# A change to a kernel

A Trainium2 kernel in raw Bass. Each change is traced through the code before it is run; then its result is given, and at the end why.

## The inputs

The reference program's inputs, by name, type and shape:

~~~text
x: float32 [64, 32, 512]
ctx_1024: float32 [64, 257, 512]
L0_xattn_ln_gamma: float32 [512]
L0_xattn_ln_beta: float32 [512]
L0_xattn_w_q: float32 [512, 1024]
L0_xattn_w_kv: float32 [512, 2048]
L0_xattn_w_out: float32 [1024, 512]
L0_xattn_b_out: float32 [512]
L0_xattn_gate: float32 [1]
L0_attn_W_Q: float32 [512, 512]
L0_attn_W_K: float32 [512, 512]
L0_attn_W_V: float32 [512, 512]
L0_ffn_w_gate: int32 [1536, 512]
L0_ffn_w_up: int32 [1536, 512]
L0_ffn_w_down: int32 [512, 1536]
~~~

## The kernel

This version passes the check below. Parts that the changes do not touch are left out, as marked.

~~~python
from contextlib import ExitStack
from dataclasses import dataclass
import concourse.bass as bass
from concourse import mybir
ALU = mybir.AluOpType
ACT = mybir.ActivationFunctionType
F32 = mybir.dt.float32
F32R = mybir.dt.float32r
AX_X = mybir.AxisListType.X
P = 128
EPS = 1e-5
class Count:
    def __init__(self, sem, per, credit=0):
        self.sem, self.per, self.credit = sem, per, credit
    def at(self, turn, n):
        first = turn if isinstance(turn, int) else turn.min_val
        assert first * self.per + self.credit + n > 0
        return turn * self.per + (self.credit + n)
class Chain:
    def __init__(self, eng, sem, turn, per, before=0):
        self.eng, self.sem, self.turn, self.per, self.n = eng, sem, turn, per, before
# ... lines 22 to 25 left out
class Scope:
    def __init__(self, nc, ctx, name):
        self.nc, self.ctx, self.name = nc, ctx, name
    def sb(self, name, shape, dt=F32):
        return self.ctx.enter_context(self.nc.sbuf_tensor(f"{self.name}_{name}", shape, dt, align_bytes=64))
    def pair(self, name, shape):
        return self.sb(name + "_hi", shape, F32R), self.sb(name + "_lo", shape, F32R)
    def psum(self):
        return self.ctx.enter_context(self.nc.psum_tensor(f"{self.name}_ps", [P, 8, 512], F32))
    def sem(self, name):
        return self.ctx.enter_context(self.nc.semaphore(f"{self.name}_{name}"))
    def count(self, name, per, credit=0):
        return Count(self.sem(name), per, credit)
def f32(ap):
    return ap.bitcast(F32)
# ... lines 41 to 44 left out
class WeightSplit:
    RING = 6
    def __init__(self, s, pieces, width, dt=F32, scale=1.0):
        self.pieces, self.scale = pieces, scale
# ... lines 49 to 56 left out
    def round(self, act, numbers):
        for n in numbers:
            act.wait_ge(self.loaded[n % self.RING], 16 * (n // self.RING + 1))
            act.activation(self.pieces[n][1], self.raw[n % self.RING][:, :], ACT.Copy, scale=self.scale)\
                .then_inc(self.hi_done, 1)
    def split(self, dve, numbers):
        for n in numbers:
            dve.wait_ge(self.loaded[n % self.RING], 16 * (n // self.RING + 1))
            dve.wait_ge(self.hi_done, n + 1)
            dve.scalar_tensor_tensor(self.pieces[n][2], self.raw[n % self.RING][:, :], self.scale,
# ... lines 67 to 72 left out
    chain.step(ins)
    dve.memset(shifted[:, 0:tiles], EPS)
    for i in range(tiles):
        ins = dve.bn_aggr(moments[:, i, :], stats[:, i, :])
    chain.step(ins)
    dve.tensor_tensor(shifted[:, 0:tiles], shifted[:, 0:tiles], moments[:, 0:tiles, 1], ALU.add)\
        .then_inc(asked.sem, 1)
def norm_scale(dve, dst, src, moments, rstd, tiles):
    for i in range(tiles):
# ... lines 82 to 88 stand in the diff
    N = TT * P
    TURNS = tokens // N
    with ExitStack() as ctx:
        s = Scope(nc, ctx, "q")
        w = s.pair("wq", [P, DC * inner])
        wsrc = wq.rearrange("(c p) n -> c p n", p=P)
        pieces = []
        for h in range(inner // dim):
            for c in range(DC):
                a = c * inner + h * dim
                pieces.append((wsrc[c, :, h * dim:(h + 1) * dim], w[0][:, a:a + dim], w[1][:, a:a + dim]))
        weights = WeightSplit(s, pieces, dim)
        wt = [t[:, :].rearrange("p (c n) -> p c n", c=DC) for t in w]
        xin, xn, xn2 = s.sb("xin", [P, TT, dim]), s.sb("xn", [P, TT, dim]), s.sb("xn2", [P, TT, dim])
        stats, moments = s.sb("stats", [P, TT, 6]), s.sb("moments", [P, TT, 2])
        shifted, rstd, power = s.sb("shifted", [P, TT]), s.sb("rstd", [P, TT]), s.sb("power", [P, TT])
        ident = s.sb("ident", [P, P])
        g, b = s.sb("gamma", [P, DC]), s.sb("beta", [P, DC])
        affine = s.sb("affine", [P, DC, N])
        xT = [s.pair(f"xT{i}", [P, DC, N]) for i in range(2)]
# ... lines 109 to 116 stand in the diff
        var_ready, rstd_done, power_set = s.count("var_ready", 2), s.count("rstd_done", 2), s.sem("power_set")
        turned, affine_done = s.count("turned", DC), s.count("affine_done", DC, 0)
        xhi_done, xlo_done = s.count("xhi_done", DC), s.count("xlo_done", DC)
        q_ready, q_done = s.count("q_ready", PAIRS), s.count("q_done", PAIRS)
        block = ctx.enter_context(nc.Block())
        @block.sync
        def _(sp):
            def load(tokens_of):
                sp.dma_start(xin[:, :, :], x[tokens_of, :].rearrange("(i p) d -> p i d", p=P))\
                    .then_inc(x_loaded.sem, 16)
            for i in range(TT):
                sp.dma_start(xin[:, i, :], x[i * P:(i + 1) * P, :]).then_inc(x_first[i], 16)
            sp.sem_inc(x_loaded.sem, 16)
            sp.dma_start(ident[:, :], identity).then_inc(once, 16)
            sp.dma_start(g[:, :], gamma).then_inc(once, 16)
            sp.dma_start(b[:, :], beta).then_inc(once, 16)
# ... lines 133 to 135 left out
            sp.dma_start(ahead.wk[:, :, :], ahead.wk_src).then_inc(early, 16)
            sp.dma_start(ahead.w_v[:, :, :], ahead.wv_src).then_inc(early, 16)
            sp.dma_start(ahead.raw_T[:, :, :], ahead.T_src).then_inc(early, 16)
            sp.dma_start(ahead.raw_n[:, :, :], ahead.n_src).then_inc(early, 16)
# ... lines 140 to 142 left out
            for done in q_stored:
                sp.wait_ge(done.sem, done.at(0, 16))
            sp.dma_start(ahead.q[:, :, :], q_dram[:, :, 0:P]).then_inc(early, 16)
# ... lines 146 to 164 left out
        def _(dve):
            def normalise(t, chain):
                if t > 0:
                    dve.wait_ge(x_loaded.sem, x_loaded.at(t, 16))
# ... lines 169 to 175 left out
            def split_x(t):
                if t == 0:
                    dve.wait_ge(once, 48)
# ... lines 179 to 190 left out
        def _(act):
            for done in q_stored:
                act.sem_inc(done.sem, 16)
            weights.round(act, range(len(pieces)))
            def high_x(t):
                for c in range(DC):
                    act.wait_ge(affine_done.sem, affine_done.at(t, c + 1))
                    act.activation(xT[t % 2][0][:, c, :], affine[:, c, :], ACT.Copy).then_inc(xhi_done.sem, 1)
            high_x(0)
            for t in range(TURNS):
                def store(m):
                    act.wait_ge(q_done.sem, q_done.at(t, 2 * m + 2))
                    act.dma_start(q_dram[:, 2 * m:2 * m + 2, t * N:t * N + N], q[:, 2 * m:2 * m + 2, :])\
                        .then_inc(q_stored[m].sem, 16)
                for j in range(PAIRS):
                    act.wait_ge(q_ready.sem, q_ready.at(t, j + 1))
                    if j % 2 == 0:
                        act.wait_ge(q_stored[j // 2].sem, q_stored[j // 2].at(t, 0))
                    act.activation(q[:, j, :], ps[:, 4 + j % 4, :], ACT.Copy, scale=scale).then_inc(q_done.sem, 1)
                    if j % 2 == 0 and j > 0:
                        store(j // 2 - 1)
# ... lines 212 to 219 stand in the diff
                pe.wait_ge(normed.sem, normed.at(t, 1))
                for c in range(DC):
                    if t > 0:
                        pe.wait_ge(affine_done.sem, affine_done.at(t - 1, c + 1))
                    for i in range(TT):
                        mm = pe.transpose(ps[:, c, i * P:(i + 1) * P], xn2[:, i, c * P:(c + 1) * P], ident[:, :])
                    mm.then_inc(turned.sem, 1)
            pe.wait_ge(once, 48)
            turn_x(0)
            for t in range(TURNS):
                for j in range(PAIRS):
                    if t > 0 or j >= 4:
                        pe.wait_ge(q_done.sem, q_done.at(t, j - 3))
                    if j == 5 and t + 1 < TURNS:
                        turn_x(t + 1)
                    for c in range(DC):
                        if t == 0 and j % 4 == 0:
                            pe.wait_ge(weights.lo_done, j + c + 1)
                        if j == 0:
                            pe.wait_ge(xlo_done.sem, xlo_done.at(t, c + 1))
# ... lines 240 to 246 stand in the diff
    tokens = q_dram.shape[2]
# ... lines 248 to 253 stand in the diff
    TILES = heads // HT
    BLOCKS = KT * P // SQ
    HE = inner // heads
    assert SK == KT * P + 1 and TILES == 4 and DC == 4 and KT == 2 and 2 * HE == P
    s = Scope(nc, ctx, "x")
    wk, w_v, q, raw_n, raw_T = ahead.wk, ahead.w_v, ahead.q, ahead.raw_n, ahead.raw_T
    fold = hw.fold
    mix = s.sb("mix", [P, DC, GB, heads * SQ])
    cn = [s.pair(f"cn{i}", [P, KT, dim]) for i in range(2)]
    cT = hw.cT
    prob = s.sb("prob", [P, TILES, SKE])
    pT = [s.pair(f"pT{i}", [P, KT, heads * SQ]) for i in range(2)]
    last_p = s.sb("last_p", [P, TILES, GB, SQ])
    last_v = s.sb("last_v", [P, inner])
    last_z, last_t = s.sb("last_z", [P, TILES, SQ]), s.sb("last_t", [P, TILES, SQ])
    own = s.sb("own", [P, GB])
    o = s.pair("o", [P, PAIRS // 2, P])
    blocks = s.sb("blocks", [P, BLOCKS, TILES, SQ])
    prob_T = s.sb("prob_T", [P, KT, heads * SQ])
    negmax, total, share = s.sb("negmax", [P, TILES]), s.sb("total", [P, TILES]), s.sb("share", [P, TILES])
    S_BANK, M_BANK = (0, 1, 2, 5), (6, 7)
    O_BANK = (6, 7)
# ... lines 276 to 282 stand in the diff
    nlo_done, Tlo_done = s.count("nlo_done", GB), s.count("Tlo_done", GB)
    fold_ready = s.count("fold_ready", PAIRS)
    fold_hi, fold_lo = s.count("fold_hi", 2 * PAIRS), s.count("fold_lo", 2 * PAIRS)
    scores_ready = s.count("scores_ready", GB * TILES)
    max_done, exp_done = s.count("max_done", GB * TILES), s.count("exp_done", GB * TILES)
    share_done, probs_ready = s.count("share_done", GB * TILES), s.count("probs_ready", GB * TILES)
    last_ready, last_turned = s.count("last_ready", GB), s.count("last_turned", 1)
    turned = s.count("turned", GB * TILES)
    moved = s.count("moved", 16 * HT * GB)
# ... lines 292 to 297 left out
    l_loaded, v_ready, v_copied, v_stored = s.sem("l_loaded"), s.sem("v_ready"), s.sem("v_copied"), s.sem("v_stored")
    all_last, lT = mix[0:B, 0, 0:2, :], mix[:, 1, 0, 0:DC * B].rearrange("p (c b) -> p c b", c=DC)
    slots = [wk[:, j, :] for j in range(PAIRS)]
    slots += [a[:, :, :].rearrange("p j n -> p (j n)")[:, h * dim:(h + 1) * dim] for a in (q, raw_T) for h in range(2)]
    RING, PIECES = len(slots), len(hw.pieces)
    w_loaded = [s.sem(f"w_loaded{i}") for i in range(RING)]
    w_hi_done, w_lo_done = s.sem("w_hi_done"), [s.sem("w_lo_pool"), s.sem("w_lo_dve")]
    def w_low(eng, numbers):
        for n in numbers:
            eng.wait_ge(w_hi_done, n + 1)
            eng.tensor_tensor(hw.pieces[n][2], slots[n % RING], f32(hw.pieces[n][1]), ALU.subtract)\
                .then_inc(w_lo_done[n % 2], 1)
# ... lines 310 to 315 stand in the diff
        def load_T(t, b):
            sp.dma_start(raw_T[:, :, :], ctx_T[t * GB + b].rearrange("(c p) k -> p c k", p=P)).then_inc(T_loaded.sem, 16)
        def load_n(t, b):
            sp.dma_start(raw_n[:, :, :], ahead.by_blocks(ctx_nat[t * GB + b, 0:KT * P, :]))\
                .then_inc(n_loaded.sem, 16)
        def exchange(t, b):
            sp.wait_ge(turned.sem, turned.at(t, (b + 1) * TILES))
            for g in range(HT):
                sp.dma_start(prob_T[:, :, g * P:(g + 1) * P],
                             blocks[g * SQ:(g + 1) * SQ, :, :, :].rearrange("p (m k) i n -> p m k (i n)", k=KT))\
                    .then_inc(moved.sem, 16)
        def load_q(t, ahead):
            sp.dma_start(q[:, :, :], q_dram[:, :, bass.ds((t + ahead) * P, P)]).then_inc(q_loaded.sem, 16)
        def load_v(t):
            sp.wait_ge(o_ready.sem, o_ready.at(t, 0))
            for g in range(HT):
                dst = last_v[g * SQ:g * SQ + GB, :].rearrange("b (i g e) -> b i g e", g=HT, e=HE)[:, :, g, :]
                src = v_dram[bass.ds(t * GB, GB), :].rearrange("b (i g e) -> b i g e", g=HT, e=HE)[:, :, g, :]
                sp.dma_start(dst, src).then_inc(v_loaded.sem, 16)
        def store_out(t, m):
            sp.wait_ge(o_lo_done.sem, o_lo_done.at(t, m + 1))
            for dst, src in zip((o_hi, o_lo), o):
                sp.dma_start(dst[4 * m:4 * m + 4, :, bass.ds(t * P, P)].rearrange("j p n -> p j n"), f32(src[:, :, :]))\
                    .then_inc(o_stored.sem, 16)
        def load_w(numbers):
            for n in numbers:
                if n == 0:
                    sp.wait_ge(fold_ready.sem, fold_ready.at(TURNS - 1, PAIRS))
                if n == PAIRS + 2:
# ... lines 345 to 347 left out
                sp.dma_start(slots[n % RING], hw.pieces[n][0]).then_inc(w_loaded[n % RING], 16)
        def turn(t, more):
            load_v(t)
            if more:
                sp.wait_ge(fold_ready.sem, fold_ready.at(t, PAIRS))
# ... lines 353 to 359 left out
            else:
                load_w(range(PAIRS // 2 + 1))
# ... lines 362 to 364 left out
            if not more:
                load_w(range(PAIRS // 2 + 1, PAIRS + 2))
# ... lines 367 to 373 left out
            if not more:
                load_w(range(PAIRS + 2, RING))
                first_loads(0)
                load_w(range(RING, RING + 4))
                first_loads(1)
            store_out(t, 0)
            if more:
                exchange(t, GB)
                sp.wait_ge(nlo_done.sem, nlo_done.at(t, GB + 1))
                load_n(t, GB + 1)
                sp.wait_ge(Tlo_done.sem, Tlo_done.at(t, GB + 3))
                load_T(t, GB + 3)
# ... lines 386 to 397 stand in the diff
            load_T(0, b + 1)
        exchange(0, 0)
        sp.wait_ge(nlo_done.sem, nlo_done.at(0, 1))
# ... lines 401 to 406 stand in the diff
        turn(TURNS - 1, False)
    def gpsimd(pool, first_bias):
        def low_T(t, b):
            pool.wait_ge(Thi_done.sem, Thi_done.at(t, b + 1))
            pool.tensor_tensor(cT[b % 2][1][:, :, 0:SK], raw_T[:, :, :], f32(cT[b % 2][0][:, :, 0:SK]),
                               ALU.subtract).then_inc(Tlo_done.sem, 1)
        def low_n(t, b):
            pool.wait_ge(nhi_done.sem, nhi_done.at(t, b + 1))
            pool.tensor_tensor(cn[b % 2][1][:, :, :], raw_n[:, :, :], f32(cn[b % 2][0][:, :, :]),
                               ALU.subtract).then_inc(nlo_done.sem, 1)
        def normalise(t, b):
            for i in range(TILES):
                pool.wait_ge(share_done.sem, share_done.at(t, b * TILES + i + 1))
# ... lines 420 to 424 left out
        def turn(t, more):
# ... lines 426 to 438 left out
            else:
                pool.wait_ge(scores_ready.sem, scores_ready.at(t, GB * TILES))
# ... lines 441 to 446 left out
        last.then_inc(cleared, 1)
        low_T(0, 0)
        low_T(0, 1)
        normalise(0, 0)
        low_n(0, 0)
        low_T(0, 2)
        with pool.Fori(0, TURNS - 1) as t:
            turn(t, True)
# ... lines 455 to 472 stand in the diff
                                   start=c == 0, stop=c == DC - 1)
                mm.then_inc(v_ready, 1)
        def score_tile(b, i):
            for c in range(DC):
                mm = three(pe, ps[:, S_BANK[i], 0:SKE], [a[:, c, b, i * P:(i + 1) * P] for a in fold],
# ... lines 478 to 484 stand in the diff
        def scores(t, b):
            pe.wait_ge(Tlo_done.sem, Tlo_done.at(t, b + 1))
            for i in range(TILES):
                pe.wait_ge(exp_done.sem, exp_done.at(t, (b - 1) * TILES + i + 1))
                score_tile(b, i)
# ... lines 490 to 495 stand in the diff
                pe.wait_ge(o_lo_done.sem, o_lo_done.at(t, 0))
            for k in range(KT):
                if c == 0:
                    pe.wait_ge(pT_lo.sem, pT_lo.at(t, b * KT + k + 1))
                mm = three(pe, ps[:, M_BANK[c % 2], :], [a[:, k, c * P:(c + 1) * P] for a in cn[b % 2]],
                           [a[:, k, :] for a in pT[b % 2]], k == 0, k == KT - 1)
            mm.then_inc(mixed.sem, 1)
        def out_half(t, m):
            for j in range(4 * m, 4 * m + 4):
# ... lines 505 to 512 left out
                if j == 0:
                    pe.wait_ge(v_loaded.sem, v_loaded.at(t, 16 * HT))
                    pe.wait_ge(last_kept.sem, last_kept.at(t, 1))
                for h in range(2):
                    n = 2 * j + h
                    mm = pe.matmul(out[h], last_v[:, n * HE:(n + 1) * HE],
                                   last_p[:, n // HT, :, :].rearrange("p b q -> p (b q)"), start=False, stop=True)
            mm.then_inc(o_ready.sem, 1)
        def turn(t, more):
# ... lines 522 to 528 left out
            if more:
                pe.wait_ge(exp_done.sem, exp_done.at(t, GB * TILES))
# ... lines 531 to 537 left out
            for c in range(DC):
                mix_chunk(t, 3, c)
            out_half(t, 0)
            if more:
                fold_pair(t, 1, 6)
                fold_pair(t, 1, 7)
                for i in range(TILES):
                    first_scores(t, 1, i)
            out_half(t, 1)
# ... lines 547 to 559 stand in the diff
    def vector(dve, first_bias):
        def row_max(t, b, i):
            dve.wait_ge(scores_ready.sem, scores_ready.at(t, b * TILES + i + 1))
            dve.tensor_reduce(negmax[:, i:i + 1], ps[:, S_BANK[i], 0:SK], AX_X, ALU.max, negate=True)\
                .then_inc(max_done.sem, 1)
        def invert(t, b, i):
            dve.wait_ge(exp_done.sem, exp_done.at(t, b * TILES + i + 1))
            dve.reciprocal(share[:, i:i + 1], total[:, i:i + 1]).then_inc(share_done.sem, 1)
        def turn_tiles(t, b, tiles):
            for i in tiles:
                dve.wait_ge(probs_ready.sem, probs_ready.at(t, b * TILES + i + 1))
                dve.transpose(blocks[:, :, i, :], prob[:, i, 0:KT * P].rearrange("p (k n) -> p k n", n=SQ))\
                    .then_inc(turned.sem, 1)
        def first_softmax(t, b):
            for i in range(TILES):
# ... lines 575 to 579 left out
            invert(t, b, TILES - 1)
            turn_tiles(t, b, (2, 3))
        def split_probs(t, b):
            for k in range(KT):
                dve.wait_ge(pT_hi.sem, pT_hi.at(t, b * KT + k + 1))
                dve.tensor_tensor(pT[b % 2][1][:, k, :], prob_T[:, k, :], f32(pT[b % 2][0][:, k, :]), ALU.subtract)\
                    .then_inc(pT_lo.sem, 1)
        def keep_mix(t, b, c):
            dve.wait_ge(mixed.sem, mixed.at(t, b * DC + c + 1))
            dve.tensor_copy(mix[:, c, b, :], ps[:, M_BANK[c % 2], :]).then_inc(mix_kept.sem, 1)
        def low_fold(t, ahead, j):
            for h in range(2):
# ... lines 592 to 598 stand in the diff
            dve.transpose(last_t[:, :, :], last_z[:, :, :]).then_inc(last_turned.sem, 1)
            dve.wait_ge(last_turned.sem, last_turned.at(t, 1))
            dve.wait_ge(o_ready.sem, o_ready.at(t, 0))
            dve.tensor_tensor(last_p[:, :, :, :],
                              last_t[:, :, :].rearrange("p i (b q) -> p i b q", b=1).to_broadcast([P, TILES, GB, SQ]),
                              own[:, :].rearrange("p (i b q) -> p i b q", i=1, q=1).to_broadcast([P, TILES, GB, SQ]),
                              ALU.mult).then_inc(last_kept.sem, 1)
        def low_out(t, m):
            dve.wait_ge(o_hi_done.sem, o_hi_done.at(t, m + 1))
            dve.tensor_tensor(o[1][:, :, :], ps[:, O_BANK[m], :].rearrange("p (j n) -> p j n", n=P),
                              f32(o[0][:, :, :]), ALU.subtract).then_inc(o_lo_done.sem, 1)
        def turn(t, more):
            row_max(t, 1, 0)
            row_max(t, 1, 1)
            split_probs(t, 0)
            invert(t, 1, 0)
            row_max(t, 1, 2)
            invert(t, 1, 1)
# ... lines 617 to 622 stand in the diff
            turn_tiles(t, 1, (1, 2, 3))
            keep_mix(t, 0, 2)
            keep_mix(t, 0, 3)
            row_max(t, 2, 0)
            row_max(t, 2, 1)
            invert(t, 2, 0)
            split_probs(t, 1)
            row_max(t, 2, 2)
            invert(t, 2, 1)
# ... lines 632 to 650 left out
            turn_tiles(t, 3, range(TILES))
# ... lines 652 to 672 left out
            low_out(t, 0)
            if more:
                low_fold(t, 1, 6)
                low_fold(t, 1, 7)
                first_softmax(t, GB)
            else:
                w_low(dve, range(9, 15, 2))
            low_out(t, 1)
            if not more:
# ... lines 682 to 692 stand in the diff
    def scalar(act, first_tanh):
        def high_T(t, b):
            act.wait_ge(T_loaded.sem, T_loaded.at(t, 16 * (b + 1)))
            if b >= 2:
                act.wait_ge(scores_ready.sem, scores_ready.at(t, (b - 1) * TILES))
            act.activation(cT[b % 2][0][:, :, 0:SK], raw_T[:, :, :], ACT.Copy).then_inc(Thi_done.sem, 1)
        def high_n(t, b):
            act.wait_ge(n_loaded.sem, n_loaded.at(t, 16 * (b + 1)))
            if b >= 2:
                act.wait_ge(mixed.sem, mixed.at(t, (b - 1) * DC))
            act.activation(cn[b % 2][0][:, :, :], raw_n[:, :, :], ACT.Copy).then_inc(nhi_done.sem, 1)
        def exps(t, b, tiles):
            for i in tiles:
                act.wait_ge(max_done.sem, max_done.at(t, b * TILES + i + 1))
                if b > 0:
                    act.wait_ge(turned.sem, turned.at(t, (b - 1) * TILES + i + 1))
                    if i == 0:
                        act.wait_ge(last_ready.sem, last_ready.at(t, b))
                act.activation(prob[:, i, 0:SK], ps[:, S_BANK[i], 0:SK], ACT.Exp,
                               bias=negmax[:, i:i + 1], accum_out=total[:, i:i + 1]).then_inc(exp_done.sem, 1)
        def high_probs(t, b):
            if b >= 2:
                act.wait_ge(mixed.sem, mixed.at(t, (b - 1) * DC))
            act.wait_ge(moved.sem, moved.at(t, 16 * HT * (b + 1)))
            for k in range(KT):
                act.activation(pT[b % 2][0][:, k, :], prob_T[:, k, :], ACT.Copy).then_inc(pT_hi.sem, 1)
        def high_fold(t, ahead, j):
# ... lines 720 to 726 stand in the diff
                act.wait_ge(w_loaded[n % RING], 16 * (n // RING + 1))
                if n == 0:
                    act.wait_ge(scores_ready.sem, scores_ready.at(TURNS - 1, GB * TILES))
                act.activation(hw.pieces[n][1], slots[n % RING], ACT.Copy).then_inc(w_hi_done, 1)
        def high_out(t, m):
            act.wait_ge(o_ready.sem, o_ready.at(t, m + 1))
            act.wait_ge(o_stored.sem, o_stored.at(t, 32 * m))
            act.activation(o[0][:, :, :], ps[:, O_BANK[m], :].rearrange("p (j n) -> p j n", n=P), ACT.Copy)\
                .then_inc(o_hi_done.sem, 1)
        def turn(t, more):
            exps(t, 1, (0,))
            high_probs(t, 0)
            exps(t, 1, (1, 2, 3))
            high_n(t, 1)
            high_T(t, 3)
            exps(t, 2, (0, 1))
            high_probs(t, 1)
            exps(t, 2, (2, 3))
            high_n(t, 2)
            exps(t, 3, range(TILES))
            if more:
                high_T(t, 4)
            high_probs(t, 2)
            high_n(t, 3)
            if more:
                for j in range(3):
                    high_fold(t, 1, j)
            high_probs(t, 3)
            if more:
                for j in range(3, 6):
                    high_fold(t, 1, j)
                high_T(t, 5)
# ... lines 759 to 761 left out
            if more:
                high_fold(t, 1, 6)
                high_fold(t, 1, 7)
                exps(t, GB, range(TILES))
                high_n(t, GB)
                high_T(t, GB + 2)
            else:
                w_high(range(RING, 16))
                first_tanh()
            high_out(t, 1)
            if not more:
# ... lines 773 to 789 stand in the diff
    def late_weights(dve):
        w_low(dve, range(17, PIECES, 2))
    return Programs(sync=sync, gpsimd=gpsimd, tensor=tensor, vector=vector, scalar=scalar), \
        AfterCross(mixed=mixed, turned=turned, last_ready=last_ready, o_stored=o_stored, w_lo_done=w_lo_done,
                   late_weights=late_weights, last=TURNS - 1, batches=GB)
class Ahead:
    def __init__(self, nc, ctx, ctx_nat, ctx_T, wkT, wv, turn):
        s = Scope(nc, ctx, "e")
        B, SK, dim = ctx_nat.shape
        inner = wv.shape[1]
        DC, PAIRS, KT = dim // P, inner // P, SK // P
        self.start = aligned(nc.sbuf_base)
        self.wk, self.wk_src = s.sb("wk", [P, PAIRS, dim]), wkT.rearrange("(j p) d -> p j d", p=P)
        self.w_v, self.wv_src = s.sb("wv", [P, DC, inner]), wv.rearrange("(c p) n -> p c n", p=P)
        self.raw_T, self.T_src = s.sb("raw_T", [P, DC, SK]), ctx_T[0].rearrange("(c p) k -> p c k", p=P)
        self.raw_n = s.sb("raw_n", [P, KT, dim])
        self.n_src = self.by_blocks(ctx_nat[0, 0:KT * P, :])
        self.q = s.sb("q", [P, PAIRS, turn])
# ... lines 808 to 810 left out
class HeadWeights:
    def __init__(self, nc, ctx, out_w, wqkv, pairs, group, keys):
        dim = out_w.shape[1]
        per = dim // P
        s = Scope(nc, ctx, "w")
# ... lines 816 to 825 left out
        self.pieces = [(src, hi, lo) for src, (hi, lo) in zip(pieces, places)]
# ... lines 827 to 833 left out
        self.nc, self.name, self.at = nc, name, aligned(start)
# ... lines 835 to 839 left out
        self.at = aligned(self.at + size)
# ... lines 841 to 843 left out
def heads_and_mlp(nc, ctx, ps, ident, start, cross, ahead, hw, x, bias, gate, o_hi, o_lo, x2, identity, same_token, wg, wu, wd, out, scale):
    tokens, dim = x.shape
    PAIRS, DC, TT = o_hi.shape[0], dim // P, 4
    TURNS = tokens // (TT * P)
# ... lines 848 to 851 left out
    s = Scope(nc, ctx, "a")
    wo, w3 = hw.wo, hw.w3
# ... lines 854 to 864 left out
    oT = [None, area.pair("oT1", [P, PAIRS, P])]
# ... lines 866 to 871 left out
    oT[0] = area.pair("oT0", [P, PAIRS, P])
# ... lines 873 to 884 left out
    on_ahead, on_space = Area(nc, "f", ahead.start), [Area(nc, "f" + n, o) for n, o in zip(("hi", "lo"), hw.start)]
    on_turned = Area(nc, "ft", hw.turned_start)
    w_g, w_u = [on_ahead.pair("wg0", [P, DC, dim])], [on_ahead.pair("wu0", [P, DC, dim])]
    raw = [on_ahead.sb(f"raw{i}", [P, dim], mybir.dt.int32) for i in range(6)]
    assert on_ahead.at <= hw.start[0]
# ... lines 890 to 911 left out
    for n, count in enumerate((2, 4, HC - 6)):
# ... lines 913 to 917 left out
    Y, Q, XT, K, OUT, V, VT, DOTS = 0, 0, 1, 2, 2, 3, 3, 4
    once, power_set, tanh_done, bias_done = s.sem("once"), s.sem("power_set"), s.sem("tanh_done"), s.sem("bias_done")
# ... lines 920 to 937 left out
    m = Scope(nc, ctx, "f")
# ... lines 939 to 941 left out
    m_x_loaded, y_loaded = m.count("x_loaded", 16), m.count("y_loaded", 16)
# ... lines 943 to 951 left out
    M_XT, GATE, UP = 4, 4, 5
# ... lines 953 to 964 left out
    def first_loads(sp, part):
        c, last = cross, cross.last
# ... lines 967 to 972 left out
        if part == 1:
            sp.wait_ge(c.mixed.sem, c.mixed.at(last, c.mixed.per))
            for dst, src in ((mask[:, :], same_token), (gated_bias[:, :], bias.partition_broadcast(P)),
                             (gate_b[:, :], gate.partition_broadcast(P))):
                sp.dma_start(dst, src).then_inc(once, 16)
    def load(sp, t, i):
        n = t * (TT * P) + i * P
        for dst, src in zip(oT[i % 2], (o_hi, o_lo)):
# ... lines 981 to 983 left out
    def sync(sp):
        def step(t, i):
            if tile_of(t, i) == 10:
                for done in x2_stored:
                    sp.wait_ge(done.sem, done.at(1, 0))
                load_rows(m_xn, 0, m_x_loaded)
            if there(t, i + 2) and i >= 0:
                sp.wait_ge(y_ready.sem, y_ready.at(t, i + 1))
                sp.wait_ge(x1_done.sem, x1_done.at(t, i + 1))
                if tile_of(t, i) == 0:
                    sp.wait_ge(cross.o_stored.sem, cross.o_stored.at(cross.last + 1, 0))
# ... lines 995 to 1003 left out
        def load_w(numbers):
            for n in numbers:
                if n == 0:
                    for done in cross.w_lo_done:
                        sp.wait_ge(done, len(hw.pieces) // 2)
# ... lines 1009 to 1015 left out
        def load_rows(dst, of_turn, done):
            sp.dma_start(dst[:, :, :], x2[bass.ds(of_turn * N, N), :].rearrange("(i p) d -> p i d", p=P))\
                .then_inc(done.sem, 16)
        def turn(t, more):
            sp.wait_ge(stored.sem, stored.at(t, 0))
            load_rows(y, t, y_loaded)
            if tile_of(t, 0) == 0:
                load_w(range(FIRST + RING, len(pieces)))
                for done in x2_stored:
                    sp.wait_ge(done.sem, done.at(TURNS, 0))
# ... lines 1026 to 1046 left out
    def gpsimd(pool):
# ... lines 1048 to 1070 left out
        pool.sem_inc(x2_done.sem, 4)
        for done in x2_stored:
            pool.sem_inc(done.sem, 16)
# ... lines 1074 to 1079 left out
    def tensor(pe):
        def project(t, i, k, bank, done):
            for c in range(DC):
                mm = three(pe, ps[:, bank, :], [a[:, c * P:(c + 1) * P] for a in xT],
                           [a[c] for a in w3[k]], c == 0, c == DC - 1)
            mm.then_inc(done.sem, 1)
        def step(t, i):
            if tile_of(t, i) == 0:
                add_out(t, 1, DOTS)
            if there(t, i):
                pe.wait_ge(normed.sem, normed.at(t, i + 1))
                for c in range(DC):
                    mm = pe.transpose(ps[:, XT, c * P:(c + 1) * P], xn[:, 0, c * P:(c + 1) * P], ident[:, :])
                mm.then_inc(x_turned.sem, 1)
# ... lines 1094 to 1126 left out
        def weights_done(pieces):
            for done in cross.w_lo_done:
                pe.wait_ge(done, pieces // 2)
        def add_out(t, i, bank):
            pe.wait_ge(in_loaded[i % 2].sem, in_loaded[i % 2].at(t, 48 * (i // 2 + 1)))
            for j in range(PAIRS):
                mm = three(pe, ps[:, bank, :], [a[:, j, :] for a in oT[i % 2]], [a[j] for a in wo], j == 0, j == PAIRS - 1)
            mm.then_inc(y_ready.sem, 1)
        def turn_v(t, i):
            pe.wait_ge(vT_done.sem, vT_done.at(t, i))
            for u in range(G):
                mm = pe.transpose(ps[:, VT, u * P:(u + 1) * P], vT[:, u * P:(u + 1) * P], ident[:, :])
            mm.then_inc(v_turned.sem, 1)
        def products(t, i, bank):
            pe.wait_ge(qT_done.sem, qT_done.at(t, i))
            pe.wait_ge(kT_done.sem, kT_done.at(t, i))
            for u in range(G):
                for r in range(R):
                    g = slice(r * HD, (r + 1) * HD)
                    mm = pe.matmul(ps[:, bank + r, u * P:(u + 1) * P], kT[g, u * P:(u + 1) * P],
                                   qT[g, u * P:(u + 1) * P], start=True, stop=True)
                    if u == G - 1:
                        mm.then_inc(dots_ready.sem, 1)
        def weighted(t, i):
            pe.wait_ge(masked.sem, masked.at(t, R * i))
            pe.wait_ge(rows_done.sem, rows_done.at(t, i))
            for u in range(G):
                for r in range(R):
                    to = ps[r * HD:(r + 1) * HD, OUT, :].rearrange("p (h g t) -> p h g t", g=G, t=GT)
                    mm = pe.matmul(to[:, :, u, :], v_rows[:, u, r, :], weights[:, r, u * P:(u + 1) * P],
                                   start=True, stop=True)
            mm.then_inc(out_ready.sem, 1)
        def turn_rows(of_turn, c, bank):
# ... lines 1160 to 1163 left out
            for i in range(TT):
                mm = pe.transpose(ps[:, bank, i * P:(i + 1) * P], m_xn[:, i, c * P:(c + 1) * P], ident[:, :])
            mm.then_inc(m_turned.sem, 1)
        def first(t):
            return isinstance(t, int) and t == 0
        def gate_up(t, k, half):
# ... lines 1170 to 1175 left out
            w, bank, done = ((w_g, GATE, gate_ready), (w_u, UP, up_ready))[half]
            n, col = k // PER, slice(k % PER * P, k % PER * P + P)
            for c in range(DC):
                if k == 0 and half == 0:
                    pe.wait_ge(m_xlo.sem, m_xlo.at(t, c + 1))
                mm = three(pe, ps[:, bank + 2 * (k % 2), :], [a[:, c, col] for a in w[n]],
                           [a[:, c, :] for a in m_xT], c == 0, c == DC - 1)
            mm.then_inc(done.sem, 1)
        def down(t, k):
# ... lines 1185 to 1189 left out
            for i in range(TT):
                mm = three(pe, ps[:, i, :], [a[:, i * P:(i + 1) * P] for a in h[k % 2]],
                           [a[:, :] for a in w_d[k]], k == 0, k == HC - 1)
                if k == HC - 1:
                    mm.then_inc(sum_ready.sem, 1)
            if k < HC - 1:
                mm.then_inc(down_done.sem, 1)
# ... lines 1197 to 1222 left out
        weights_done(PAIRS)
# ... lines 1224 to 1228 left out
    def first_tanh(act):
        act.wait_ge(once, 48)
        act.activation(tanh_b[:, :], gate_b[:, :], ACT.Tanh).then_inc(tanh_done, 1)
    def scalar(act):
        def step(t, i):
            if there(t, i):
                act.wait_ge(x_turned.sem, x_turned.at(t, i + 1))
                act.activation(xT[0][:, :], ps[:, XT, :], ACT.Copy).then_inc(xhi_done.sem, 1)
# ... lines 1237 to 1244 left out
            if there(t, i):
                for src, shift, done in ((ks, k_shift, k_exp), (qs, q_shift, q_exp)):
                    act.wait_ge(shift.sem, shift.at(t, i + 1))
                    act.activation(src[:, :], src[:, :], ACT.Exp).then_inc(done.sem, 1)
                    if tile_of(t, i) == LAST:
                        high_rows(0, 2 if src is ks else 3, XT)
        def keep_v(t, i):
            act.wait_ge(v_turned.sem, v_turned.at(t, i))
            act.activation(v_rows[:, :, :, :], ps[:, VT, :].rearrange("p (g r e) -> p g r e", g=G, r=R), ACT.Copy)\
                .then_inc(rows_done.sem, 1)
        def first_high(numbers):
            for n in numbers:
                scaled = raw[n % RING][:, :].bitcast(F32)
                act.wait_ge(w_loaded[n % RING], 16 * (n // RING + 1))
                act.activation(scaled, raw[n % RING][:, :], ACT.Copy, scale=scale).then_inc(first_scaled, 1)
                act.wait_ge(first_scaled, n + 1)
                act.activation(pieces[n][1], scaled, ACT.Copy).then_inc(first_hi, 1)
        def high_w(numbers):
            for n in numbers:
                act.wait_ge(w_loaded[n % RING], 16 * (n // RING + 1))
                act.activation(pieces[n][1], raw[n % RING][:, :], ACT.Copy, scale=scale).then_inc(w_hi, 1)
        def high_rows(of_turn, c, bank):
            act.wait_ge(m_turned.sem, m_turned.at(of_turn, c + 1))
            act.activation(m_xT[0][:, c, :], ps[:, bank, :], ACT.Copy).then_inc(m_xhi.sem, 1)
        def turn(t, more):
            for k in range(HC):
# ... lines 1271 to 1279 left out
                act.activation(h[k % 2][0][:, :], h32[:, :], ACT.Copy).then_inc(hhi_done.sem, 1)
                if tile_of(t, 0) == 0:
                    high_w(LATER.get(k, ()))
# ... lines 1283 to 1285 left out
        act.sem_inc(rows_done.sem, 1)
        act.sem_inc(stored.sem, 16)
# ... lines 1288 to 1292 left out
    def first_bias(dve):
        dve.wait_ge(once, 48)
        dve.wait_ge(tanh_done, 1)
        dve.tensor_scalar(gated_bias[:, :], gated_bias[:, :], tanh_b[:, 0:1], None, ALU.mult).then_inc(bias_done, 1)
    def vector(dve):
# ... lines 1298 to 1329 left out
        def step(t, i, chain):
# ... lines 1331 to 1352 left out
            if there(t, i + 1):
                dve.wait_ge(rstd_done.sem, rstd_done.at(t, n + 1))
                norm_scale(dve, xn, src, moments, rstd, 1).then_inc(normed.sem, 1)
                if tile_of(t, n) == 0:
                    cross.late_weights(dve)
# ... lines 1358 to 1409 left out
        def low_w(numbers):
            for n in numbers:
                dve.wait_ge(w_hi, n - FIRST + 1)
                dve.scalar_tensor_tensor(pieces[n][2], raw[n % RING][:, :], scale, f32(pieces[n][1]), ALU.mult,
                                         ALU.subtract).then_inc(w_lo, 1)
        def turn(t, more, chain, heads):
            for k in range(HC):
# ... lines 1417 to 1425 left out
                if heads and k == 0:
                    normalise(TURNS - 1, TT - 1, heads)
# ... lines 1428 to 1430 left out
                if heads and k == 1:
# ... lines 1432 to 1435 left out
                if heads and k == 0:
# ... lines 1437 to 1440 left out
                if heads:
                    low_w(LATER.get(k, ()))
# ... lines 1443 to 1449 left out
        dve.sem_inc(o_done.sem, 2)
        dve.sem_inc(y_done.sem, 1)
# ... lines 1452 to 1489 left out
def build(nc, x, ctx_nat, ctx_T, last_T, gamma, beta, wq, wkT, wv, w_out, b_out, gate, aq, ak, av, wg, wu, wd,
          identity, same_token, out):
    tokens, dim = x.shape
    inner = wq.shape[1]
    B = ctx_nat.shape[0]
    def scratch(name, shape, dt=F32):
        return nc.dram_tensor(name, shape, dt, kind="Internal").ap()
    q_dram = scratch("q", [P, inner // P, tokens])
    o_hi, o_lo = (scratch(n, [inner // P, P, tokens]) for n in ("o_hi", "o_lo"))
    v_dram = scratch("v", [B, inner])
    x2 = scratch("x2", [tokens, dim])
# ... lines 1501 to 1512 stand in the diff
            wg, wu, wd, out, 1.0 / 127.0)
        block = ctx.enter_context(nc.Block())
        @block.sync
        def _(sp):
            cross.sync(sp, lambda part: first_loads(sp, part))
            late.sync(sp)
        @block.gpsimd
        def _(pool):
            cross.gpsimd(pool, lambda: first_rows(pool))
            late.gpsimd(pool)
        @block.tensor
        def _(pe):
            cross.tensor(pe)
            late.tensor(pe)
        @block.vector
        def _(dve):
            cross.vector(dve, lambda: first_bias(dve))
            late.vector(dve)
        @block.scalar
        def _(act):
            cross.scalar(act, lambda: first_tanh(act))
            late.scalar(act)
def kernel(**inputs):
# ... lines 1536 to 1539 left out
    B, SQ, dim = a["x"].shape
    inner = a["L0_xattn_w_q"].shape[1]
    ctx = a["ctx_1024"]
    w_kv = a["L0_xattn_w_kv"]
    heads = 16
    laid = {
        "x": a["x"].reshape(B * SQ, dim),
        "ctx_nat": ctx,
        "ctx_T": ctx.transpose(0, 2, 1),
        "last_T": ctx[:, -1, :].T,
        "gamma": a["L0_xattn_ln_gamma"].reshape(-1, P).T,
        "beta": a["L0_xattn_ln_beta"].reshape(-1, P).T,
        "wq": a["L0_xattn_w_q"],
        "wkT": w_kv[:, :inner].T,
        "wv": w_kv[:, inner:],
# ... lines 1555 to 1563 left out
        "identity": np.eye(P, dtype=np.float32),
        "same_token": np.kron(np.ones((heads, heads), np.float32), np.eye(P // heads, dtype=np.float32)),
# ... lines 1566 to 1570 left out
    out = nc.dram_tensor("out", [B * SQ, dim], F32, kind="ExternalOutput").ap()
    build(nc, out=out, **aps)
    r = run_bass_kernel_spmd(nc, [laid], core_ids=[0])
    return r.results[0]["out"].reshape(B, SQ, dim)
~~~

## The check

Each version is built for the chip and then run in the instruction-level simulator with its race detector on. The run must end, and the outputs must be finite and agree with the reference within bounds. A version can fail by a data race, a semaphore race, a deadlock, NaN or inf, wrong values, a read of memory that it has not written, or a refusal by the build. The simulator fills memory that was never written with NaN and refuses most reads of bytes that still belong to an earlier tile.

## Change 1, to the kernel above

~~~diff
--- before.py
+++ after.py
@@ -82,7 +82,7 @@
         ins = dve.tensor_scalar(dst[:, i, :], src[:, i, :], moments[:, i, 0:1], rstd[:, i:i + 1],
                                 ALU.subtract, ALU.mult)
     return ins
-def project_queries(nc, ahead, x, gamma, beta, wq, q_dram, identity, scale):
+def project_queries(nc, ahead, q_stored, x, gamma, beta, wq, q_dram, identity, scale):
     tokens, dim = x.shape
     inner = wq.shape[1]
     DC, PAIRS, TT = dim // P, inner // P, 4
@@ -109,8 +109,7 @@
         q = s.sb("q", [P, PAIRS, N])
         ps = s.psum()
         x_first = [s.sem(f"x_first{i}") for i in range(TT)]
-        once, x_loaded, q_stored = s.sem("once"), s.count("x_loaded", 16), [s.count(f"q_stored{m}", 16, 16)
-                                                                               for m in range(PAIRS // 2)]
+        once, x_loaded = s.sem("once"), s.count("x_loaded", 16)
         normed, early = s.count("normed", 1), s.sem("early")
         DVE_STEPS, SCALED = 5, 3
         dve_chain = s.sem("dve_chain")
@@ -212,8 +211,6 @@
                     if j == 5 and t + 1 < TURNS:
                         high_x(t + 1)
                 store(PAIRS // 2 - 1)
-            for done in q_stored:
-                act.wait_ge(done.sem, 16 * TURNS + 16)
         @block.tensor
         def _(pe):
             def turn_x(t):
@@ -240,7 +237,7 @@
                         mm = three(pe, ps[:, 4 + j % 4, :], [a[:, c, j * P:(j + 1) * P] for a in wt],
                                    [a[:, c, :] for a in xT[t % 2]], c == 0, c == DC - 1)
                     mm.then_inc(q_ready.sem, 1)
-def cross_attention(nc, ctx, ps, ident, hw, ahead, ctx_nat, ctx_T, last_T, q_dram, v_dram, o_hi, o_lo, identity, heads):
+def cross_attention(nc, ctx, ps, ident, hw, ahead, q_stored, ctx_nat, ctx_T, last_T, q_dram, v_dram, o_hi, o_lo, identity, heads):
     B, SK, dim = ctx_nat.shape
     inner = v_dram.shape[1]
     DC, PAIRS = dim // P, inner // P
@@ -248,6 +245,7 @@
     SQ = tokens // B
     GB = P // SQ
     TURNS = B // GB
+    Q_TURNS = tokens // (4 * P)
     KT = SK // P
     SKE = SK + 1
     HT = P // SQ
@@ -276,7 +274,9 @@
     A, B2, C = (0, 1), (2, 5), (3, 4)
     FOLD_BANK = (A, B2, C, A, B2, C, C, B2)
     FOLD_AFTER = {3: 2, 4: 4, 5: 6, 6: 12, 7: 10}
-    once, cleared = s.sem("once"), s.sem("cleared")
+    FIRST_FOLD_BANK = (A, B2, C, M_BANK, A, B2, C, M_BANK)
+    FIRST_FOLD_AFTER = {4: 2, 5: 4, 6: 6, 7: 8}
+    ident_loaded, own_loaded, cleared = s.sem("ident_loaded"), s.sem("own_loaded"), s.sem("cleared")
     q_loaded, v_loaded = s.count("q_loaded", 16), s.count("v_loaded", 16 * HT)
     n_loaded, T_loaded = s.count("n_loaded", 16 * GB), s.count("T_loaded", 16 * GB)
     nhi_done, Thi_done = s.count("nhi_done", GB), s.count("Thi_done", GB)
@@ -310,6 +310,10 @@
     def place(h):
         at = h % HT * TILES + h // HT
         return slice(at * SQ, (at + 1) * SQ)
+    def fold_order(ahead, j):
+        if ahead:
+            return FOLD_BANK[j], FOLD_AFTER.get(j, 0)
+        return FIRST_FOLD_BANK[j], FIRST_FOLD_AFTER.get(j, 0)
     def of_head(a, h):
         return a[:, :, :, h * SQ:(h + 1) * SQ].rearrange("p c b n -> p (c b) n")
     def sync(sp, first_loads):
@@ -386,12 +390,12 @@
             else:
                 load_w(range(RING + 4, PIECES))
             store_out(t, 1)
-        sp.dma_start(ident[:, :], identity).then_inc(once, 16)
+        for done in (q_loaded, T_loaded, n_loaded):
+            sp.sem_inc(done.sem, 16)
+        sp.dma_start(ident[:, :], identity).then_inc(ident_loaded, 16)
         sp.dma_start(lT, last_T.rearrange("(c p) b -> p c b", p=P)).then_inc(l_loaded, 16)
-        for done in (T_loaded, q_loaded, n_loaded):
-            sp.sem_inc(done.sem, 16)
         for g in range(HT):
-            sp.dma_start(own[g * SQ:(g + 1) * SQ, :], identity[0:SQ, 0:GB]).then_inc(once, 16)
+            sp.dma_start(own[g * SQ:(g + 1) * SQ, :], identity[0:SQ, 0:GB]).then_inc(own_loaded, 16)
         sp.wait_ge(cleared, 1)
         for b in range(2):
             sp.wait_ge(Tlo_done.sem, Tlo_done.at(0, b + 1))
@@ -401,6 +405,8 @@
         load_n(0, 1)
         sp.wait_ge(Tlo_done.sem, Tlo_done.at(0, 3))
         load_T(0, 3)
+        for done in q_stored:
+            sp.wait_ge(done.sem, done.at(Q_TURNS, 0))
         sp.wait_ge(v_stored, 16)
         with sp.Fori(0, TURNS - 1) as t:
             turn(t, True)
@@ -455,18 +461,20 @@
         turn(TURNS - 1, False)
     def tensor(pe):
         def fold_pair(t, ahead, j):
+            banks, after = fold_order(ahead, j)
             if j == 0:
                 pe.wait_ge(q_loaded.sem, q_loaded.at(t, 16 * (ahead + 1)))
-            if j in FOLD_AFTER:
-                pe.wait_ge(fold_lo.sem, fold_lo.at(t, 2 * PAIRS * ahead + FOLD_AFTER[j]))
+            if after:
+                pe.wait_ge(fold_lo.sem, fold_lo.at(t, 2 * PAIRS * ahead + after))
             for c in range(DC):
                 for h in range(2):
                     r = slice(h * HE, (h + 1) * HE)
-                    mm = pe.matmul(ps[:, FOLD_BANK[j][h], c * P:(c + 1) * P], wk[r, j, c * P:(c + 1) * P],
+                    mm = pe.matmul(ps[:, banks[h], c * P:(c + 1) * P], wk[r, j, c * P:(c + 1) * P],
                                    q[r, j, :], start=True, stop=True)
             mm.then_inc(fold_ready.sem, 1)
         def last_values():
             pe.wait_ge(l_loaded, 16)
+            pe.wait_ge(fold_lo.sem, fold_lo.at(0, 2 * PAIRS))
             for h in range(2):
                 for c in range(DC):
                     mm = pe.matmul(ps[0:B, M_BANK[h], :], lT[:, c, :], w_v[:, c, h * 512:(h + 1) * 512],
@@ -478,7 +486,7 @@
                            [a[:, c, :] for a in cT[b % 2]], c == 0, c == DC - 1)
             mm.then_inc(scores_ready.sem, 1)
         def first_scores(t, ahead, i):
-            pe.wait_ge(fold_lo.sem, fold_lo.at(t, 2 * PAIRS * ahead + (8, 8, 16, 16)[i]))
+            pe.wait_ge(fold_lo.sem, fold_lo.at(t, 2 * PAIRS * ahead + ((8, 8, 16, 16) if ahead else (10, 10, 12, 16))[i]))
             if i == 0:
                 pe.wait_ge(Tlo_done.sem, Tlo_done.at(t, GB * ahead + 1))
             score_tile(0, i)
@@ -490,6 +498,8 @@
         def mix_chunk(t, b, c):
             if c == 0:
                 pe.wait_ge(nlo_done.sem, nlo_done.at(t, b + 1))
+            if b == 0 and c == 0:
+                pe.wait_ge(v_copied, 1)
             if b > 0 or c >= 2:
                 pe.wait_ge(mix_kept.sem, mix_kept.at(t, b * DC + c - 1))
             else:
@@ -547,13 +557,11 @@
         pe.sem_inc(o_ready.sem, 2)
         for j in range(PAIRS):
             fold_pair(0, 0, j)
-            if j == 2:
-                last_values()
-        pe.wait_ge(once, 16)
+        pe.wait_ge(ident_loaded, 16)
         pe.wait_ge(cleared, 1)
         for i in range(TILES):
             first_scores(0, 0, i)
-        pe.wait_ge(v_copied, 1)
+        last_values()
         with pe.Fori(0, TURNS - 1) as t:
             turn(t, True)
         turn(TURNS - 1, False)
@@ -592,7 +600,7 @@
                 n = 2 * j + h
                 dve.wait_ge(fold_hi.sem, fold_hi.at(t, 2 * PAIRS * ahead + n + 1))
                 hi, lo = (of_head(a, n) for a in fold)
-                dve.tensor_tensor(lo, ps[:, FOLD_BANK[j][h], :].rearrange("p (c n) -> p c n", n=SQ), f32(hi),
+                dve.tensor_tensor(lo, ps[:, fold_order(ahead, j)[0][h], :].rearrange("p (c n) -> p c n", n=SQ), f32(hi),
                                   ALU.subtract).then_inc(fold_lo.sem, 1)
         def keep_last(t):
             dve.wait_ge(last_ready.sem, last_ready.at(t, GB))
@@ -617,6 +625,7 @@
             row_max(t, 1, 3)
             invert(t, 1, 2)
             invert(t, 1, 3)
+            dve.wait_ge(v_stored, 16)
             keep_mix(t, 0, 0)
             turn_tiles(t, 1, (0,))
             keep_mix(t, 0, 1)
@@ -682,11 +691,10 @@
                 first_bias()
                 w_low(dve, (15,))
         dve.sem_inc(o_lo_done.sem, 2)
-        dve.wait_ge(once, 16 + 16 * HT)
         for j in range(PAIRS):
             low_fold(0, 0, j)
         first_softmax(0, 0)
-        dve.wait_ge(v_stored, 16)
+        dve.wait_ge(own_loaded, 16 * HT)
         with dve.Fori(0, TURNS - 1) as t:
             turn(t, True)
         turn(TURNS - 1, False)
@@ -720,7 +728,7 @@
             act.wait_ge(fold_ready.sem, fold_ready.at(t, PAIRS * ahead + j + 1))
             for h in range(2):
                 act.activation(of_head(fold[0], 2 * j + h),
-                               ps[:, FOLD_BANK[j][h], :].rearrange("p (c n) -> p c n", n=SQ), ACT.Copy)\
+                               ps[:, fold_order(ahead, j)[0][h], :].rearrange("p (c n) -> p c n", n=SQ), ACT.Copy)\
                     .then_inc(fold_hi.sem, 1)
         def w_high(numbers):
             for n in numbers:
@@ -773,17 +781,18 @@
                 w_high(range(16, PIECES))
         act.sem_inc(o_stored.sem, 32)
         high_T(0, 0)
-        high_fold(0, 0, 0)
+        for j in range(PAIRS):
+            high_fold(0, 0, j)
         high_T(0, 1)
-        for j in range(1, PAIRS):
-            high_fold(0, 0, j)
+        exps(0, 0, range(TILES))
+        for done in q_stored:
+            act.wait_ge(done.sem, done.at(Q_TURNS, 0))
+        high_n(0, 0)
+        high_T(0, 2)
         act.wait_ge(v_ready, 2)
         act.activation(all_last, ps[0:B, M_BANK[0]:M_BANK[0] + 2, :], ACT.Copy).then_inc(v_copied, 1)
         act.wait_ge(v_copied, 1)
         act.dma_start(v_dram.rearrange("b (h n) -> b h n", h=2), all_last).then_inc(v_stored, 16)
-        exps(0, 0, range(TILES))
-        high_n(0, 0)
-        high_T(0, 2)
         with act.Fori(0, TURNS - 1) as t:
             turn(t, True)
         turn(TURNS - 1, False)
@@ -1501,12 +1510,14 @@
     HEADS = 16
     with ExitStack() as ctx:
         ahead = Ahead(nc, ctx, ctx_nat, ctx_T, wkT, wv, P)
-        project_queries(nc, ahead, x, gamma, beta, wq, q_dram, identity, (inner // HEADS) ** -0.5)
+        r = Scope(nc, ctx, "r")
+        q_stored = [r.count(f"q_stored{m}", 16, 16) for m in range(inner // P // 2)]
+        project_queries(nc, ahead, q_stored, x, gamma, beta, wq, q_dram, identity, (inner // HEADS) ** -0.5)
         hw = HeadWeights(nc, ctx, w_out, (aq, ak, av), inner // P, 4, ctx_T.shape[2] + 1)
         s = Scope(nc, ctx, "s")
         ident, ps = s.sb("ident", [P, P]), s.psum()
         start = nc.sbuf_base
-        cross, after = cross_attention(nc, ctx, ps, ident, hw, ahead, ctx_nat, ctx_T, last_T, q_dram, v_dram, o_hi, o_lo,
+        cross, after = cross_attention(nc, ctx, ps, ident, hw, ahead, q_stored, ctx_nat, ctx_T, last_T, q_dram, v_dram, o_hi, o_lo,
                                        identity, HEADS)
         late, (first_loads, first_rows, first_tanh, first_bias) = heads_and_mlp(
             nc, ctx, ps, ident, start, after, ahead, hw, x, b_out, gate, o_hi, o_lo, x2, identity, same_token,
~~~

### Trace

1. Hunks in order.
- `project_queries` gains the argument `q_stored`; its local counts go, and ACT's closing wait `16 * TURNS + 16` is removed.
- `cross_attention` gains `q_stored` and `Q_TURNS`.
- New tables `FIRST_FOLD_BANK` and `FIRST_FOLD_AFTER`; `once` becomes `ident_loaded` and `own_loaded`; new helper `fold_order`.
- SP: credits issued first, semaphores split, a `q_stored` wait added before the `v_stored` wait.
- PE: `fold_pair` takes banks from the helper, `last_values` moves after `first_scores` with a `fold_lo` wait, the `first_scores` thresholds change, and `mix_chunk` waits on `v_copied`.
- DVE: banks from the helper, the `v_stored` wait moves to before `keep_mix(t, 0, 0)`, and the `once` wait becomes `own_loaded`.
- ACT: `high_fold` loop, `exps`, `q_stored` waits, `high_n`, `high_T(0, 2)`, then the v copy and store.
- `build`: scope `r` holds the `q_stored` semaphores.

2. Sizes. From `2 * HE == P`, 16 heads and `TILES == 4`: inner = 1024, PAIRS = 8, DC = 4, HT = GB = 4, SQ = 32, SK = 257, SKE = 258. PSUM banks: A = (0,1), B2 = (2,5), C = (3,4), M = (6,7).

3. `q_stored` values. ACT credits 16, and each turn's `store(m)` adds 16. The last value is 16·Q+16, with Q = tokens/512 in both functions; `done.at(Q_TURNS, 0)` is 16·Q+16. Could two stores on one semaphore mix their partial increments? ACT waits `q_stored[j // 2].at(t, 0)` before it rewrites q, and so before it issues the next store of that m. Only one store per semaphore is in flight. The early SP wait `at(0, 16)` = 32 therefore means the first store landed. Scope `r` keeps the semaphores alive past the inner `ExitStack`. This closes.

4. Who writes the old q tile's SBUF while its last stores still read it? Offsets are counted from the end of `Ahead`. In the first phase: wq pair 32768, six raw slots of 2048 = 12288 (declarations left out; RING and width are printed), xin/xn/xn2 24576, small tiles 384, ident 512, gamma and beta 128, affine 8192, xT 32768. So q occupies about [111616, 128000).
In the second phase, `hw` declarations are left out. Its fold pair needs 2 × 32 KiB, and four cT tiles of 4128 bytes about 16.1 KiB, so hw ends near 82048. Then ident 512, mix 32768 over about [82560, 115328), cn 16384 to about 131712, then prob. On these sizes q lies under the tail of mix and most of cn. Fold, cT, prob and later tiles are clear of it.

5. The overlapping writers. The first write of cn[0] hi is `high_n(0, 0)` on ACT, after ACT's own `act.wait_ge(done.sem, done.at(Q_TURNS, 0))`. `low_n(0, 0)` on Pool waits `nhi_done`, which follows it. cn[1] is written later by the same chain. The tail of mix is `mix[:, 3, ...]` with b near 2 or 3. `keep_mix` waits `mixed`, whose matmuls waited `nlo_done`, hence after the same waits. The early users of mix, `all_last` (c = 0) and `lT` (c = 1, from about 90752), lie below 111616. `exps(0, 0)` writes prob before the waits, but prob starts near 131.7 thousand bytes, above 128000. Ordered on the printed sizes; the hidden declarations leave some doubt.

6. DRAM. `load_q(t, 1)` reads later columns of `q_dram`, from inside turns only. SP waits all four counts before its loop. The first 128 columns came through `ahead.q` after the first store. No unordered read is found.

7. First folds. j = 0..3 fill eight distinct banks. j = 4 reuses A with `after` = 2, which is pair 0's two `fold_lo` increments; j = 5 reuses B2 at 4, j = 6 reuses C at 6, and j = 7 reuses M at 8. ACT's read precedes DVE's through `fold_hi`, so `fold_lo` covers both. `high_fold` and `low_fold` use the same `fold_order(ahead, j)`. With ahead = 1 the old tables are returned, and their values are all nonzero, so `if after` equals the old membership test.

8. First scores. Tile i uses heads 4i..4i+3, so it needs lo counts 4, 8, 12, 16. Its bank must also be free: banks 0 and 1 were last used by pair 4 (heads 8, 9), released by count 10. Banks 2 and 5 were last used by pair 5, released by 12. Maxima: 10, 10, 12, 16, exactly the new tuple. No PE write meets a DVE read in the same bank, which the Trainium skill names as a collision error.

9. `last_values`. It writes banks 6 and 7, last used by pairs 3 and 7. `fold_lo.at(0, 16)` covers both, and `l_loaded` covers lT. ACT waits `v_ready` 2 and reads both banks. Does the first mix chunk overwrite bank 6 too soon? `pe.wait_ge(v_copied, 1)` at b = 0, c = 0 precedes it on PE, and bank 7 follows in program order. Neighbouring scores use banks 0, 1, 2, 5.

10. mix reuse. `keep_mix(0, 0, 0)` overwrites `all_last` while the v store may be reading it. The new `dve.wait_ge(v_stored, 16)` is directly before it, and 16 is that single DMA's full increment. `keep_mix(0, 0, 1)` overwrites lT; v_stored follows v_copied, which follows v_ready, so the matmuls have read it. On later turns the wait is already met.

11. `ident_loaded` has one DMA and is waited at 16. `own_loaded` has four and is waited at 64, their whole sum. `own` is read in `keep_last`, after the pre-loop DVE wait. Splitting removes the chance that another DMA's increments meet the PE wait. A left-out use of `once` in this function cannot be excluded, but none is printed.

12. Deadlock by hand. ACT finishes `high_T(0, 0)`; PE fills folds 0–3, ACT and DVE drain them, and folds 4–7 follow. `high_T(0, 1)` needs T_loaded 32: SP issues `load_T(0, 1)` after Tlo 1 and `cleared`, neither of which needs later ACT work. PE scores need Tlo 1 and fold_lo. DVE enters `first_softmax`, ACT runs `exps`, and Pool's `normalise(0, 0)` has its shares.
SP's `exchange(0, 0)` needs turned 4, then nlo 1, which needs `high_n(0, 0)`: its raw_n credit is there, and only store completions delay it. `high_T(0, 2)` needs T_loaded 48 (`load_T(0, 2)` issued after Tlo 2, before the exchange) and scores_ready 4. Then Tlo 3 frees `load_T(0, 3)`. ACT then meets v_ready, and v_stored frees SP and DVE. PE's `last_values` waits on nothing after ACT's folds. No cycle.

13. In the moved ACT block, `v_copied` is awaited before ACT issues the v DMA, so that source is complete. `high_n` and `high_T` write tiles apart from `all_last`. SP's reordered credits still precede its loads. Four persistent semaphores and the split of `once` add few; the total cannot be formed from the printed lines.

14. Forecast: a pass. The riskiest access is ACT's `high_n(0, 0)` write over cn, whose bytes the last q stores may still be reading; ACT's `done.at(Q_TURNS, 0)` waits close it. What remains is the hidden placement of `hw` and the raw ring, where a data race would be the likely form of failure.

Verdict before the run: it passes the check (chance of passing: 85 in 100).

### Result

The version passed the check. It also gave the right result on a Trainium2 chip.

## Why change 1 passed

A near version failed with a semaphore race:

~~~text
SemaphoreRace: PE (I-2109) waits for semaphore $130 x_once >= 16, which can be met by SP (I-1139) (incremented it to 16) and also by SP (I-1144) (incremented it to 80): on hardware the wait may pass after either.
~~~

From that version to this one:

~~~diff
--- before.py
+++ after.py
@@ -277,5 +277,5 @@
     FIRST_FOLD_BANK = (A, B2, C, M_BANK, A, B2, C, M_BANK)
     FIRST_FOLD_AFTER = {4: 2, 5: 4, 6: 6, 7: 8}
-    once, cleared = s.sem("once"), s.sem("cleared")
+    ident_loaded, own_loaded, cleared = s.sem("ident_loaded"), s.sem("own_loaded"), s.sem("cleared")
     q_loaded, v_loaded = s.count("q_loaded", 16), s.count("v_loaded", 16 * HT)
     n_loaded, T_loaded = s.count("n_loaded", 16 * GB), s.count("T_loaded", 16 * GB)
@@ -393,8 +393,8 @@
         for done in (q_loaded, T_loaded, n_loaded):
             sp.sem_inc(done.sem, 16)
-        sp.dma_start(ident[:, :], identity).then_inc(once, 16)
+        sp.dma_start(ident[:, :], identity).then_inc(ident_loaded, 16)
         sp.dma_start(lT, last_T.rearrange("(c p) b -> p c b", p=P)).then_inc(l_loaded, 16)
         for g in range(HT):
-            sp.dma_start(own[g * SQ:(g + 1) * SQ, :], identity[0:SQ, 0:GB]).then_inc(once, 16)
+            sp.dma_start(own[g * SQ:(g + 1) * SQ, :], identity[0:SQ, 0:GB]).then_inc(own_loaded, 16)
         sp.wait_ge(cleared, 1)
         for b in range(2):
@@ -558,5 +558,5 @@
         for j in range(PAIRS):
             fold_pair(0, 0, j)
-        pe.wait_ge(once, 16)
+        pe.wait_ge(ident_loaded, 16)
         pe.wait_ge(cleared, 1)
         for i in range(TILES):
@@ -695,5 +695,5 @@
             low_fold(0, 0, j)
         first_softmax(0, 0)
-        dve.wait_ge(once, 16 + 16 * HT)
+        dve.wait_ge(own_loaded, 16 * HT)
         with dve.Fori(0, TURNS - 1) as t:
             turn(t, True)
~~~

The easiest place to break is PE's wait for the identity after the first folds. In the kernel before the change, the ident DMA and four own DMAs all raise `once`, and PE waits for 16. DVE's `dve.wait_ge(once, 16 + 16 * HT)` (80) stood before `low_fold`, and PE's later `fold_pair` calls wait on `fold_lo`, so `once` was at 80 before PE reached its wait.

Moving the DVE wait behind `first_softmax` takes that protection away. The near version kept one semaphore, and the message names PE's `x_once >= 16`, met by SP at 16 and also at 80: likely the ident load and the last own load. The Trainium skill's DMA page explains the hazard: engines finish independently, so increments of several DMAs in flight can fill a count before the wanted one has landed.

Here `ident_loaded` has one DMA and is awaited at 16; `own_loaded` has four and is awaited at `16 * HT` = 64, its whole sum. Neither wait can pass on another's increments. The message decides the rule.

The other moved waits hold too: `dve.wait_ge(v_stored, 16)` guards mix before `keep_mix(t, 0, 0)`, `pe.wait_ge(v_copied, 1)` guards the M banks, and ACT's `q_stored` waits precede `high_n(0, 0)`.

The trace in hindsight. The forecast was right. Step 11 decided it: 16 for one DMA and 64 for four are whole sums, and splitting keeps other increments from PE's wait. It did not name what protected the shared semaphore before, DVE's wait for 80 ahead of `low_fold`.

The bank thresholds 10, 10, 12, 16, the offsets 111616 and 128000, and the `q_stored` end value 16·Q+16 recount correctly.

Steps 4 and 5 rested on left-out `hw` and ring declarations. The passing run settles for the simulator that the overlap of the last q stores with mix and cn is ordered, and that no hidden use of `once` is left in this function.

To carry over. When a wait on a semaphore shared by several DMAs is moved later, check whether another engine's wait for a smaller count relied on it through a chain; if so, keep such a chain, or order each increment that the smaller wait does not count after that wait or after the increments it counts, or give each wait a semaphore whose whole sum it awaits.
